# A change to a kernel

A Trainium2 kernel in raw Bass. Each change is traced through the code before it is run; then its result is given, and at the end why.

## The inputs

From the reference program:

~~~python
kernel_name = 'mk_adaln_d1_jaxref_r4_376f7b'
~~~

The reference program's inputs, by name, type and shape:

~~~text
L0_attn_x: float32 [1, 2048, 512]
L0_attn_Q_w: float32 [16, 512, 128]
L0_attn_Q_b: float32 [16, 128]
L0_attn_K_w: float32 [16, 512, 128]
L0_attn_K_b: float32 [16, 128]
L0_attn_V_w: float32 [16, 512, 128]
L0_attn_V_b: float32 [16, 128]
L0_attn_O_w: float32 [16, 128, 512]
L0_attn_O_b: float32 [512]
L0_ffn_Wr: float32 [512, 64]
L0_ffn_router_bias: float32 [64]
L0_ffn_Wg: float32 [64, 512, 128]
L0_ffn_Wu: float32 [64, 512, 128]
L0_ffn_Wd: float32 [64, 128, 512]
L0_ffn_Sg: float32 [2, 512, 512]
L0_ffn_Su: float32 [2, 512, 512]
L0_ffn_Sd: float32 [2, 512, 512]
L0_c: float32 [1, 512]
L0_wmod: float32 [512, 3072]
~~~

## The kernel

This version passes the check below. Parts that the changes do not touch are left out, as marked.

~~~python
from contextlib import ExitStack
import numpy as np
import concourse.bass as bass
from concourse import mybir
F32 = mybir.dt.float32
F32R = mybir.dt.float32r
BF16 = mybir.dt.bfloat16
F16 = mybir.dt.float16
I32 = mybir.dt.int32
U32 = mybir.dt.uint32
ALU = mybir.AluOpType
ACT = mybir.ActivationFunctionType
AX_X = mybir.AxisListType.X
P = 128
class SbufMap:
    def __init__(self, nc, at):
        self.nc, self.at = nc, at
    def place(self, name, shape, dtype):
        size = int(np.prod(shape[1:])) * (2 if dtype in (BF16, F16) else 4)
        t = self.nc.alloc_sbuf_tensor_at(name, list(shape), dtype, offset=self.at)
        self.at += (size + 31) // 32 * 32
        return t
def adaln_block(nc, x, Q_w, Q_b, K_w, K_b, V_w, V_b, O_w, O_b, Wr, router_bias, Wg, Wu, Wd, Sg, Su, Sd,
                c_in, wmod, out):
    _, S, D = x.shape
    H, _, DH = Q_w.shape
    E, _, HE = Wg.shape
    NS, _, HS = Sg.shape
    TOPK = 4
    CAP = 128
    NT = S // P
    DC = D // P
    QB = S // 512
    TB = 4
# ... lines 35 to 41 stand in the diff
    yb_dram = nc.dram_tensor("yb_dram", [E * CAP, D], F32, kind="Internal").ap()
    with ExitStack() as ctx:
        def sem(name):
            return ctx.enter_context(nc.semaphore(name))
# ... lines 46 to 52 stand in the diff
        base = (nc.sbuf_base + 63) // 64 * 64
        keep = SbufMap(nc, base)
        ident = keep.place("ident", [P, P], F32)
        causal = keep.place("causal", [P, TB * P], BF16)
        modT = keep.place("modT", [P, 6 * DC], F32)
        scale_a = keep.place("scale_a", [P, DC], F32)
        scale_b = keep.place("scale_b", [P, DC], F32)
        ga_bc = keep.place("ga_bc", [P, D], F32)
# ... lines 61 to 72 stand in the diff
        rinv = keep.place("rinv", [P, TB], F32)
        c_col = keep.place("c_col", [P, DC], F32)
        c_exp = keep.place("c_exp", [P, DC], F32)
        c_sig = keep.place("c_sig", [P, DC], F32)
# ... lines 77 to 105 stand in the diff
        p_hi16 = a.place("p_hi16", [P, QB, TB, 512], F16)
# ... lines 107 to 113 left out
        h_tmp = pre.place("h_tmp", [P, DC, 512], F32)
# ... lines 115 to 122 left out
        HH = TB
# ... lines 124 to 131 stand in the diff
        a_early = SbufMap(nc, w_at).place("a_early", [P, EARLY, HH, P], F32)
# ... lines 133 to 143 left out
        h2T_lo = SbufMap(nc, exps_at).place("h2T_lo", [P, DC, S], F32R)
# ... lines 145 to 151 stand in the diff
        h2_tmp = f.place("h2_tmp", [P, 512], F32)
# ... lines 153 to 223 left out
        raw_landed = [sem(f"raw_landed_{n}") for n in "qkv"]
        consts = sem("consts")
        c_step = sem("c_step")
        c_act = sem("c_act")
        mod_mm, mod_out = sem("mod_mm"), sem("mod_out")
        dve_step = sem("dve_step")
        pool_step = sem("pool_step")
        pool_waited, sp_waited, dve_waited = sem("pool_waited"), sem("sp_waited"), sem("dve_waited")
        tile_stat = sem("tile_stat")
# ... lines 233 to 241 stand in the diff
        rsum_scaled, rinv_ready = sem("rsum_scaled"), sem("rinv_ready")
# ... lines 243 to 245 left out
        at_ready, at_stored = sem("at_ready"), sem("at_stored")
# ... lines 247 to 269 left out
        xb_turned, xbT_ready = sem("xb_turned"), sem("xbT_ready")
# ... lines 271 to 277 stand in the diff
        NG = len(order)
# ... lines 279 to 281 left out
        def nth(kind, j, h):
            return h * NG + (G[kind, j] + 1)
# ... lines 284 to 287 left out
        def strips_before(j):
            return sum(units(i) for i in range(j))
# ... lines 290 to 301 left out
        NSTRIP = strips_before(QB)
# ... lines 303 to 311 left out
        TU = H // HH
# ... lines 313 to 331 left out
        SUMS = [strip[2], pv, gen[0], gen[1]]
# ... lines 333 to 344 left out
        def _(sp):
            def wait_alone(semaphore, value):
                sp.wait_ge(semaphore, value)
                sp.sem_inc(sp_waited, 1)
# ... lines 349 to 369 left out
            def load_weights(h):
                for n in range(3):
                    sp.wait_ge(w_split, h * 3 + (n + 1))
                    sp.dma_start(raw[n][:], w_dram[n][bass.ds(h + 1, 1)].rearrange("o p c d -> (o p) c d")
                                 ).then_inc(raw_landed[n], 16)
# ... lines 375 to 403 left out
            def store_at(h, j):
                wait_alone(at_ready, h * QB + (j + 2))
                sp.dma_start(at_dram[bass.ds(h, 1), :, 512 * j:512 * j + 512].rearrange("o p s -> (o p) s"), at_f[:]
                             ).then_inc(at_stored, 16)
            def stage(h, j, prev, nxt):
                if j == 0:
# ... lines 410 to 423 stand in the diff
                if hd < WOS:
                    sp.wait_ge(w_split, 3 * H)
                else:
                    sp.wait_ge(wo_split, hd - WOS + 1)
# ... lines 428 to 550 left out
        def _(pool):
            steps = [0]
            def link(ins):
                steps[0] += 1
                ins.then_inc(pool_step, 1)
                pool.wait_ge(pool_step, steps[0])
            def wait_alone(semaphore, value):
                pool.wait_ge(semaphore, value)
                pool.sem_inc(pool_waited, 1)
            link(nc.gpsimd.memset(ident[:], 0.0))
            nc.gpsimd.affine_select(out=ident[:], in_=ident[:], compare_op=ALU.not_equal, fill=1.0, base=0,
                                    pattern=[[-1, P]], channel_multiplier=1).then_inc(consts, 1)
            diagonal = causal[:, (TB - 1) * P:TB * P]
            link(nc.gpsimd.memset(causal[:], 0.0))
# ... lines 565 to 570 stand in the diff
                link(nc.gpsimd.tensor_scalar(veps[:, tiles], meanvar[:, tiles, 1], EPS, None, ALU.add))
                nc.gpsimd.tensor_tensor(rstd[:, tiles], veps[:, tiles], neghalf[:, tiles], ALU.pow
                                        ).then_inc(ln_rstd, 1)
            def ln_lo(b):
# ... lines 575 to 622 stand in the diff
                nc.gpsimd.tensor_tensor(wo_part(1, hd), wo_raw(hd), wo_part(0, hd).bitcast(F32), ALU.subtract
                                        ).then_inc(wo_split, 1)
            pool.wait_ge(ob_landed, 16)
            nc.gpsimd.tensor_tensor(gob[:], ga_bc[:], gob[:], ALU.mult).then_inc(gob_ready, 1)
# ... lines 627 to 652 left out
            with pool.Fori(0, E // EX) as g:
                for i in range(EX):
# ... lines 655 to 657 left out
                    nc.gpsimd.indirect_dma_start(
                        out=xb[:, i, :], out_offset=None, in_=n2_dram,
                        in_offset=bass.IndirectOffsetOnAxis(ap=tok_now[:, i:i + 1], axis=0)).then_inc(xb_landed[i], 16)
            for i in range(EX):
                pool.wait_ge(yb_stored[i], 16 * (E // EX + 1))
# ... lines 663 to 675 stand in the diff
            nc.scalar.activation(c_exp[:], c_col[:], ACT.Exp, scale=-1.0).then_inc(c_act, 1)
            def ln_modulate(b):
                for ch in range(DC):
                    act.wait_ge(ln_turned, DC * b + ch + 1)
# ... lines 680 to 709 stand in the diff
                    for g in range(min(j, prev[1]) + 1):
                        act.wait_ge(p_turned[slot_of(prev[1], g)], slot_turned(prev[1], g, prev[0]))
                act.wait_ge(rinv_ready, h * NT + (TB * j + t + 1))
                row = exps[:, t, 0:512 * (j + 1)].rearrange("p (g c) -> p g c", c=512)
                nc.scalar.activation(p_hi16[:, 0:j + 1, t, :], row, ACT.Copy, scale=rinv[:, t:t + 1]).then_inc(p_hi, 1)
            def attended(h, j):
                act.wait_ge(pv_group, summed(j, j, h))
                act.wait_ge(at_stored, h * (16 * QB) + 16 * (j + 1))
                act.wait_ge(at_scaled, h * 2 + 2)
# ... lines 719 to 737 stand in the diff
                    exp_row(h, j, 2)
                    exp_row(h, j, 3)
                    gen_hi_of("q", nxt[1], nxt[0])
                    gen_hi_of("k", nxt[1], nxt[0])
                    for t in range(TB):
                        probs_hi(h, j, prev, t)
                else:
                    probs_hi(h, j, prev, 0)
                    probs_hi(h, j, prev, 1)
                    exp_row(h, j, 2)
                    exp_row(h, j, 3)
                    probs_hi(h, j, prev, 2)
                    probs_hi(h, j, prev, 3)
                if prev is not None:
                    attended(*prev)
                if j == 0:
# ... lines 754 to 764 stand in the diff
# ... lines 765 to 772 left out
            with act.Fori(0, H - 1) as h:
# ... lines 774 to 780 stand in the diff
# ... lines 781 to 785 left out
            h, j, prev = H - 1, QB - 1, (H - 1, QB - 2)
# ... lines 787 to 895 left out
        def _(dve):
            steps = [0]
            def link(ins):
                steps[0] += 1
                ins.then_inc(dve_step, 1)
                dve.wait_ge(dve_step, steps[0])
# ... lines 902 to 928 left out
            def scale_of(first, dst):
                link(nc.vector.tensor_scalar(dst[:], modT[:, first:first + DC], 1.0, None, ALU.add))
                dve.sem_inc(mod_out, 1)
# ... lines 932 to 937 left out
            def gen_out_of(kind, j, h):
# ... lines 939 to 963 stand in the diff
                for ch in range(j + 1):
                    u = strips_before(j) + t * (j + 1) + ch
# ... lines 966 to 982 stand in the diff
                nc.vector.tensor_scalar(rsum_small[:, t:t + 1], rsum[:, t:t + 1], 1.0 / PSCALE, None, ALU.mult
                                        ).then_inc(rsum_scaled, 1)
                dve.wait_ge(rsum_scaled, n)
                nc.vector.reciprocal(rinv[:, t:t + 1], rsum_small[:, t:t + 1]).then_inc(rinv_ready, 1)
            def probs_lo(h, j, t):
                dve.wait_ge(p_hi, h * NT + (TB * j + t + 1))
# ... lines 989 to 998 stand in the diff
                if j == 1:
                    gen_out_of("v", 1, h)
                if j == 0:
                    row_inverse(h, j, 2)
                    row_inverse(h, j, 3)
                    gen_out_of("q", nxt[1], nxt[0])
                    gen_out_of("k", nxt[1], nxt[0])
                    probs_lo(h, j, 0)
                    probs_lo(h, j, 1)
                else:
                    probs_lo(h, j, 0)
# ... lines 1010 to 1015 stand in the diff
                    hn, jn = nxt
# ... lines 1017 to 1035 stand in the diff
            dve.wait_ge(mod_mm, 2)
# ... lines 1037 to 1049 stand in the diff
            gen_out_of("q", 0, 0)
# ... lines 1051 to 1056 left out
            dve.sem_inc(mod_out, 1)
            dve.wait_ge(mod_mm, 6)
# ... lines 1059 to 1071 stand in the diff
            with dve.Fori(0, H - 1) as h:
# ... lines 1073 to 1079 stand in the diff
                nc.vector.tensor_tensor(h2T_lo[:, ch, cols], h2_tmp[:], h2T_hi[:, ch, cols].bitcast(F32),
                                        ALU.subtract).then_inc(ln_split, 1)
# ... lines 1082 to 1107 left out
            def out_tile(i):
# ... lines 1109 to 1116 left out
                nc.vector.tensor_tensor(acc[:, i, :], o_tmp[:], acc[:, i, :], ALU.add).then_inc(o_summed, 1)
            h, j = H - 1, QB - 1
# ... lines 1119 to 1124 stand in the diff
            probs_lo(h, j, 0)
# ... lines 1126 to 1217 left out
                dve.wait_ge(dve_step, steps[0])
# ... lines 1219 to 1225 stand in the diff
                    nc.vector.max_index(idx[:, t, :], vals[:, t, :], scores[:, t, :]).then_inc(dve_step, 1)
# ... lines 1227 to 1308 left out
            def combine_beside(step):
                if step not in COMBINE:
                    return
# ... lines 1312 to 1318 stand in the diff
                    dve.sem_inc(gath_free, 1)
# ... lines 1320 to 1324 left out
        def _(pe):
# ... lines 1326 to 1344 left out
            def project(kind, j, h):
# ... lines 1346 to 1350 left out
                if j == 0:
                    pe.wait_ge(w_split, h * 3 + (n + 1))
                for ch in range(DC):
                    cols = slice(512 * j, 512 * j + 512)
# ... lines 1355 to 1370 stand in the diff
                    last = matmul3(o[:, 0:w], qT_hi[:, rows], qT_lo[:, rows], kT_hi[:, cols], kT_lo[:, cols],
                                   True, True)
                    last.then_inc(strip_done, 1)
            def sum_values(h, j):
                pe.wait_ge(at_ready, h * QB + (j + 1))
                pe.wait_ge(v_turned, h * (16 * QB) + 16 * (j + 1))
                for g in range(j + 1):
                    slot = slot_of(j, g)
                    pe.wait_ge(p_turned[slot], slot_turned(j, g, h))
                    for kt in range(TB):
                        t0 = kt if g == j else 0
                        out = pv[:, P * t0:512].rearrange("p (t q) -> p t q", q=P)
                        last = matmul3(out, v16[:, g, 0, kt, :], v16[:, g, 1, kt, :], pT[:, slot, 0, t0:TB, kt, :],
                                       pT[:, slot, 1, t0:TB, kt, :], g == 0 and kt == 0, g == j and kt == TB - 1)
                    last.then_inc(pv_group, 1)
            def ln2_turn(b, ch):
# ... lines 1387 to 1389 left out
                if b == QB - 1 and ch >= 2:
                    pe.wait_ge(ln_mod, n - 1)
                for t in range(TB):
# ... lines 1393 to 1418 stand in the diff
            pe.wait_ge(mod_landed[0], 16)
# ... lines 1420 to 1428 stand in the diff
            pe.wait_ge(mod_landed[2], 16)
            pe.wait_ge(mod_out, 1)
            mod_rows(pv, 0)
            pe.wait_ge(mod_out, 3)
# ... lines 1433 to 1440 stand in the diff
            stage(0, 0, None, (0, 1))
            with pe.Fori(0, H - 1) as h:
# ... lines 1443 to 1449 stand in the diff
                    sum_values(H - 1, QB - 1)
                if i >= GENS:
                    pe.wait_ge(o_out, i - GENS + 1)
# ... lines 1453 to 1643 left out
~~~

## The check

Each version is built for the chip and then run in the instruction-level simulator with its race detector on. The run must end, and the outputs must be finite and agree with the reference within bounds. A version can fail by a data race, a semaphore race, a deadlock, NaN or inf, wrong values, a read of memory that it has not written, or a refusal by the build. The simulator fills memory that was never written with NaN and refuses most reads of bytes that still belong to an earlier tile.

## Change 1, to the kernel above

~~~diff
--- before.py
+++ after.py
@@ -35,7 +35,10 @@
     SC = NS * HS // P
     EPS = 1e-5
     SCALE = float(DH) ** -0.5
-    MASKED = -1e5 / SCALE
+    MASKED = -1e36
+    H_TOP, W_TOP = 2.0 ** 6, 2.0 ** 9
+    S_TOP = H_TOP * W_TOP
+    LOGIT = SCALE * W_TOP * W_TOP / (S_TOP * S_TOP)
     assert DH == P and HE == P and D == 512 and CAP == P and S <= 2048
     n2_dram = nc.dram_tensor("n2_dram", [S, D], F32, kind="Internal").ap()
     at_dram = nc.dram_tensor("at_dram", [H, P, S], F32, kind="Internal").ap()
@@ -46,7 +49,7 @@
         def bank(name):
             return ctx.enter_context(nc.psum_tensor(name, [P, 512], F32))
         STRIPS, GENS, PTS = 4, 3, 4
-        PSCALE, VMOST = 2.0 ** 14, 2.0 ** 14
+        PSCALE = 2.0 ** 14
         strip = [bank(f"strip{i}") for i in range(STRIPS)]
         gen = [bank(f"gen{i}") for i in range(GENS)]
         pv = bank("pv")
@@ -61,12 +64,16 @@
         gb_bc = keep.place("gb_bc", [P, D], F32)
         biasT = keep.place("biasT", [P, 3 * H], F32)
         bias_now = keep.place("bias_now", [P, 3], F32)
+        logit_next = keep.place("logit_next", [P, 2], F32)
+        logit_now = keep.place("logit_now", [P, 2], F32)
+        bias_s = keep.place("bias_s", [P, 2], F32)
         stats = keep.place("stats", [P, NT, 6], F32)
         meanvar = keep.place("meanvar", [P, NT, 2], F32)
         rstd = keep.place("rstd", [P, NT], F32)
         veps = keep.place("veps", [P, NT], F32)
         neghalf = keep.place("neghalf", [P, NT], F32)
         cmax = keep.place("cmax", [P, TB, QB], F32)
+        cmin = keep.place("cmin", [P, TB, QB], F32)
         nbias = keep.place("nbias", [P, TB], F32)
         rsum = keep.place("rsum", [P, TB], F32)
         rsum_small = keep.place("rsum_small", [P, TB], F32)
@@ -77,29 +84,48 @@
         sc_col = keep.place("sc_col", [P, DC], F32)
         h_most = keep.place("h_most", [P, DC], F32)
         shift_most = keep.place("shift_most", [P, DC], F32)
-        h_most_bf = keep.place("h_most_bf", [P, DC], BF16)
         v_most = keep.place("v_most", [P, 1], F32)
-        v_scale = keep.place("v_scale", [P, 1], F32)
         at_scale = keep.place("at_scale", [P, 1], F32)
         at_bias = keep.place("at_bias", [P, 1], F32)
         a = SbufMap(nc, keep.at)
         hT_at = a.at
-        hT_hi = a.place("hT_hi", [P, DC, S], F32R)
-        hT_lo = a.place("hT_lo", [P, DC, S], F32R)
-        w_at = a.at
-        w_hi_t = [a.place(f"w{n}_hi", [P, DC, P], F32R) for n in "qkv"]
-        w_lo_t = [a.place(f"w{n}_lo", [P, DC, P], F32R) for n in "qkv"]
+        hT_hi = a.place("hT_hi", [P, DC, S], F16)
+        hT_lo = a.place("hT_lo", [P, DC, S], F16)
+        w_abs = a.place("w_abs", [P, 3, DC, P], BF16)
+        w_pair = a.place("w_pair", [P, 3, 2, P], BF16)
+        w_one = a.place("w_one", [P, 3, P], BF16)
+        b_diag = a.place("b_diag", [P, 3, P], BF16)
+        w_sum = a.place("w_sum", [P, 3, P], BF16)
+        h_rows = a.place("h_rows", [P, DC, P], BF16)
+        bound = a.place("bound", [P, 3, P], F32)
+        fac = a.place("fac", [P, 3, P], F32)
+        fac_tmp = a.place("fac_tmp", [P, 3, P], F32)
+        sizesT = a.place("sizesT", [P, 3 * H], F32)
+        sizes_now = a.place("sizes_now", [P, 3], F32)
+        ones_w = a.place("ones_w", [P, P], BF16)
+        h_bound = a.place("h_bound", [P, DC], F32)
+        h_part = a.place("h_part", [P, DC], F32)
+        mod_scale = a.place("mod_scale", [P, DC], F32)
+        mod_shift = a.place("mod_shift", [P, DC], F32)
+        qk_sum = a.place("qk_sum", [P, 1], F32)
+        qk_inv = a.place("qk_inv", [P, 1], F32)
+        fac_col = a.place("fac_col", [P, 3], F32)
+        assert a.at <= hT_at + 2 * DC * S * 4
+        a.at = w_at = hT_at + 2 * DC * S * 4
+        w_hi_t = [a.place(f"w{n}_hi", [P, DC, P], F16) for n in "qkv"]
+        w_lo_t = [a.place(f"w{n}_lo", [P, DC, P], F16) for n in "qkv"]
+        a.at = w_at + 6 * DC * P * 4
         raw = [a.place(f"w{n}_raw", [P, DC, P], F32) for n in "qkv"]
         kqv_at = a.at
-        kT_hi = a.place("kT_hi", [P, S], F32R)
-        kT_lo = a.place("kT_lo", [P, S], F32R)
-        qT_hi = a.place("qT_hi", [P, 512], F32R)
-        qT_lo = a.place("qT_lo", [P, 512], F32R)
-        v16_at = a.at
+        kT_hi = a.place("kT_hi", [P, S], F16)
+        kT_lo = a.place("kT_lo", [P, S], F16)
+        qT_hi = a.place("qT_hi", [P, 512], F16)
+        qT_lo = a.place("qT_lo", [P, 512], F16)
+        a.at = v16_at = kqv_at + 2 * (S + 512) * 4
         v16 = a.place("v16", [P, QB, 2, TB, P], F16)
         vT16 = a.place("vT16", [P, 2, 512], F16)
         at_f = a.place("at_f", [P, 512], F32)
-        wv_abs = a.place("wv_abs", [P, DC, P], BF16)
+        a.at += DC * P * 2
         exps_at = a.at
         exps = a.place("exps", [P, TB, S], F32)
         halves_at = a.at
@@ -124,8 +150,10 @@
         AUS, AFS = 4, 2
         WOS = len(raw)
         assert H == QB * DC and D == 512
+        wo = SbufMap(nc, hT_at).place("wo", [P, H, 2, D], F32R)
+        assert hT_at + H * 2 * D * 4 <= w_at
         def wo_part(part, hd):
-            return (hT_hi, hT_lo)[part][:, hd % DC, D * (hd // DC):D * (hd // DC) + D]
+            return wo[:, (hd + H // 2) % H, part, :]
         def wo_raw(hd):
             return raw[hd % WOS][:].rearrange("p c d -> p (c d)")
         EARLY = 6
@@ -145,7 +173,7 @@
         assert exps_at + DC * S * 4 <= halves_at
         assert halves_at + DC * S * 4 <= pT_at
         EX = 4
-        GATHS, GATHERS_OUT = 4, 3
+        GATHS = 4
         f = SbufMap(nc, w_at)
         n2 = f.place("n2", [P, 1, TB, D], F32)
         o_tmp = f.place("o_tmp", [P, D], F32)
@@ -233,9 +261,11 @@
         ln_stats, ln_rstd, ln_norm = sem("ln_stats"), sem("ln_rstd"), sem("ln_norm")
         ln_turned, ln_mod, ln_split = sem("ln_turned"), sem("ln_mod"), sem("ln_split")
         exps_clear = sem("exps_clear")
-        w_hi, w_split, bias_ready = sem("w_hi"), sem("w_split"), sem("bias_ready")
-        abs_ready, v_bound, at_scaled = sem("abs_ready"), sem("v_bound"), sem("at_scaled")
-        v_scaled_half, v_scaled, abs_half = sem("v_scaled_half"), sem("v_scaled"), sem("abs_half")
+        w_step, w_split, bias_ready = sem("w_step"), sem("w_split"), sem("bias_ready")
+        h_bounded, w_featured, abs_ready = sem("h_bounded"), sem("w_featured"), sem("abs_ready")
+        sum_step, w_summed, w_bounds, bound_out = sem("sum_step"), sem("w_summed"), sem("w_bounds"), sem("bound_out")
+        fac_step, fac_ready = sem("fac_step"), sem("fac_ready")
+        cols_ready, at_scaled = sem("cols_ready"), sem("at_scaled")
         gen_done, gen_hi, gen_out = sem("gen_done"), sem("gen_hi"), sem("gen_out")
         strip_done, strip_out = sem("strip_done"), sem("strip_out")
         row_logits, row_probs = sem("row_logits"), sem("row_probs")
@@ -271,7 +301,7 @@
         e_gu, e_silu, e_h = sem("e_gu"), sem("e_silu"), sem("e_h")
         e_down, yb_ready = sem("e_down"), sem("yb_ready")
         yb_stored = [sem(f"yb_stored{i}") for i in range(EX)]
-        g_landed = [[sem(f"g_landed{i}_{k}") for k in range(TOPK)] for i in range(GATHS)]
+        g_landed = [[sem(f"g_landed{i}_{k}") for k in range(2)] for i in range(GATHS)]
         gath_free, combined = sem("gath_free"), sem("combined")
         out_stored = sem("out_stored")
         order = [(kind, j) for j in range(QB) for kind in "qkv"]
@@ -410,14 +440,13 @@
                     turn_values(h, 0, h)
                 turn_first_rows(h, j)
                 turn_last_rows(h, j)
-                if j == 1:
-                    load_weights(h)
                 if prev is not None:
                     store_at(*prev)
                 if nxt is not None and nxt[1] > 1:
                     turn_values(*nxt, nxt[0])
             stage(0, 0, None, (0, 1))
             with sp.Fori(0, H - 1) as h:
+                load_weights(h)
                 for hh, j, prev, nxt in stages(h, False):
                     stage(hh, j, prev, nxt)
             def load_wo(hd):
@@ -565,6 +594,7 @@
             nc.gpsimd.affine_select(out=diagonal, in_=diagonal, compare_op=ALU.is_ge, fill=MASKED, base=0,
                                     pattern=[[-1, P]], channel_multiplier=1).then_inc(consts, 1)
             nc.gpsimd.memset(neghalf[:], -0.5).then_inc(consts, 1)
+            nc.gpsimd.memset(ones_w[:], 1.0).then_inc(consts, 1)
             def ln_scales(base, b):
                 pool.wait_ge(ln_stats, base + TB * b + TB)
                 tiles = slice(TB * b, TB * b + TB)
@@ -575,48 +605,80 @@
                 for ch in range(DC):
                     pool.wait_ge(ln_mod, DC * b + ch + 1)
                     cols = slice(512 * b, 512 * b + 512)
-                    nc.gpsimd.tensor_tensor(hT_lo[:, ch, cols], h_tmp[:, ch, :], hT_hi[:, ch, cols].bitcast(F32),
+                    nc.gpsimd.tensor_tensor(hT_lo[:, ch, cols], h_tmp[:, ch, :], hT_hi[:, ch, cols],
                                             ALU.subtract).then_inc(ln_split, 1)
-            def split_lo(n, h):
-                pool.wait_ge(w_hi, h * 3 + (n + 1))
-                nc.gpsimd.tensor_tensor(w_lo_t[n][:], raw[n][:], w_hi_t[n][:].bitcast(F32), ALU.subtract
-                                        ).then_inc(w_split, 1)
-            def value_weight_sizes(h):
-                wait_alone(w_hi, h * 3 + 3)
-                wait_alone(v_bound, h + 1)
-                nc.gpsimd.tensor_scalar(wv_abs[:], raw[2][:], 0.0, 2.0, ALU.max, ALU.mult).then_inc(abs_half, 1)
-                pool.wait_ge(abs_half, h + 1)
-                nc.gpsimd.tensor_tensor(wv_abs[:], wv_abs[:], raw[2][:], ALU.subtract).then_inc(abs_ready, 1)
+            def by_feature(n):
+                return nc.gpsimd.tensor_tensor(raw[n][:], raw[n][:], h_bound[:].unsqueeze(2).to_broadcast([P, DC, P]),
+                                               ALU.mult)
             def take_bias(h):
-                src = biasT[:].rearrange("p (n h) -> p n h", n=3)[:, :, bass.ds(h, 1)].rearrange("p n o -> p (n o)")
-                nc.gpsimd.tensor_copy(bias_now[:], src).then_inc(bias_ready, 1)
-            pool.sem_inc(v_bound, 1)
-            pool.wait_ge(consts, 3)
+                for now, src in ((bias_now, biasT), (sizes_now, sizesT)):
+                    rows = src[:].rearrange("p (n h) -> p n h", n=3)[:, :, bass.ds(h, 1)].rearrange("p n o -> p (n o)")
+                    ins = nc.gpsimd.tensor_copy(now[:], rows)
+                ins.then_inc(bias_ready, 1)
+            def sizes_of_bias(out):
+                return nc.gpsimd.tensor_tensor(out[:], ident[:].unsqueeze(1).to_broadcast([P, 3, P]),
+                                               sizes_now[:].unsqueeze(2).to_broadcast([P, 3, P]), ALU.mult)
+            def split(n, h):
+                wait_alone(fac_ready, h + 1)
+                nc.gpsimd.tensor_tensor(raw[n][:], raw[n][:], fac[:, n:n + 1, :].to_broadcast([P, DC, P]), ALU.mult
+                                        ).then_inc(w_step, 1)
+                wait_alone(w_step, h * 6 + (2 * n + 1))
+                nc.gpsimd.tensor_copy(w_hi_t[n][:], raw[n][:]).then_inc(w_step, 1)
+                wait_alone(w_step, h * 6 + (2 * n + 2))
+                nc.gpsimd.tensor_tensor(w_lo_t[n][:], raw[n][:], w_hi_t[n][:], ALU.subtract).then_inc(w_split, 1)
+            def prepare(h):
+                for n in range(3):
+                    wait_alone(raw_landed[n], h * 16 + 16)
+                    by_feature(n).then_inc(w_featured, 1)
+                wait_alone(at_scaled, h * 2 + 2)
+                wait_alone(cols_ready, h)
+                take_bias(h)
+                wait_alone(bias_ready, h + 1)
+                wait_alone(w_summed, h)
+                sizes_of_bias(b_diag).then_inc(sum_step, 1)
+                wait_alone(abs_ready, h + 1)
+                nc.gpsimd.tensor_tensor(w_pair[:], w_abs[:, :, 0:2, :], w_abs[:, :, 2:4, :], ALU.add).then_inc(sum_step, 1)
+                wait_alone(sum_step, h * 3 - 1)
+                nc.gpsimd.tensor_tensor(w_one[:], w_pair[:, :, 0, :], w_pair[:, :, 1, :], ALU.add).then_inc(sum_step, 1)
+                wait_alone(sum_step, h * 3)
+                wait_alone(w_bounds, h)
+                nc.gpsimd.tensor_tensor(w_sum[:], w_one[:], b_diag[:], ALU.add).then_inc(w_summed, 1)
+                wait_alone(gen_done, nth("v", QB - 1, h - 1))
+                for n in range(3):
+                    split(n, h)
+            pool.wait_ge(consts, 4)
             ln_scales(0, 0)
             pool.wait_ge(mod_out, 1)
-            nc.gpsimd.tensor_copy(bias_now[:], biasT[:].rearrange("p (n h) -> p n h", n=3)[:, :, 0]
-                                  ).then_inc(bias_ready, 1)
+            take_bias(0)
+            pool.wait_ge(bias_ready, 1)
+            sizes_of_bias(w_sum).then_inc(w_summed, 1)
             ln_scales(0, 1)
-            split_lo(0, 0)
-            split_lo(1, 0)
-            value_weight_sizes(0)
-            split_lo(2, 0)
+            pool.wait_ge(h_bounded, 1)
+            pool.wait_ge(abs_ready, 1)
+            for n in range(3):
+                by_feature(n).then_inc(w_featured, 1)
+            pool.wait_ge(w_featured, 3)
+            split(0, 0)
             ln_lo(0)
+            split(1, 0)
             ln_scales(0, 2)
             ln_scales(0, 3)
             ln_lo(1)
+            split(2, 0)
             ln_lo(2)
+            def clear_above(t):
+                rows = exps[:, t, :].rearrange("p (j c) -> p j c", j=QB)[:, :, (t + 1) * P:]
+                nc.gpsimd.memset(rows, 0.0).then_inc(exps_clear, 1)
+            pool.wait_ge(ln_turned, NT)
+            clear_above(0)
+            clear_above(1)
             ln_lo(3)
             pool.wait_ge(ln_split, NT)
-            nc.gpsimd.memset(exps[:], 0.0).then_inc(exps_clear, 1)
+            clear_above(2)
             with pool.Fori(0, H - 1) as h:
-                split_lo(0, h + 1)
-                split_lo(1, h + 1)
-                value_weight_sizes(h + 1)
-                split_lo(2, h + 1)
-                take_bias(h + 1)
+                prepare(h + 1)
             for hd in range(H):
-                pool.wait_ge(gen_done, nth("v", hd // DC, H - 1))
+                pool.wait_ge(gen_done, nth("v", 0 if hd < H // 2 else QB - 1, H - 1))
                 pool.wait_ge(wo_landed[hd % WOS], 16 * (hd // WOS + 1))
                 nc.gpsimd.tensor_copy(wo_part(0, hd), wo_raw(hd)).then_inc(wo_hi_ready, 1)
                 pool.wait_ge(wo_hi_ready, hd + 1)
@@ -663,13 +725,13 @@
             for t in range(NT):
                 pool.wait_ge(gath_free, t + 1)
                 for k in range(TOPK):
-                    n = t * TOPK + k - GATHERS_OUT
-                    if n >= 0:
-                        pool.wait_ge(g_landed[n // TOPK % GATHS][n % TOPK], 16 * (n // (TOPK * GATHS) + 1))
+                    n = 2 * t + k // 2 - 1
+                    if k % 2 == 0 and n >= 0:
+                        pool.wait_ge(g_landed[n // 2 % GATHS][n % 2], 32 * (n // (2 * GATHS) + 1))
                     nc.gpsimd.indirect_dma_start(
                         out=gath[t % GATHS][:, k, :], out_offset=None, in_=yb_dram,
                         in_offset=bass.IndirectOffsetOnAxis(ap=slot_u[:, t, k:k + 1], axis=0)
-                    ).then_inc(g_landed[t % GATHS][k], 16)
+                    ).then_inc(g_landed[t % GATHS][k // 2], 16)
         @block.scalar
         def _(act):
             act.wait_ge(c_landed, 16)
@@ -680,30 +742,33 @@
                     if b >= 1:
                         act.wait_ge(ln_split, DC * (b - 1) + ch + 1)
                     nc.scalar.activation(hT_hi[:, ch, 512 * b:512 * b + 512], strip[ch][:], ACT.Identity,
-                                         bias=modT[:, ch:ch + 1], scale=scale_a[:, ch:ch + 1])
+                                         bias=mod_shift[:, ch:ch + 1], scale=mod_scale[:, ch:ch + 1])
                     nc.scalar.activation(h_tmp[:, ch, :], strip[ch][:], ACT.Identity,
-                                         bias=modT[:, ch:ch + 1], scale=scale_a[:, ch:ch + 1]).then_inc(ln_mod, 1)
-            def split_hi(n):
-                nc.scalar.activation(w_hi_t[n][:], raw[n][:], ACT.Copy).then_inc(w_hi, 1)
+                                         bias=mod_shift[:, ch:ch + 1], scale=mod_scale[:, ch:ch + 1]).then_inc(ln_mod, 1)
+            def weight_sizes(h):
+                act.wait_ge(w_summed, h)
+                for n in range(3):
+                    act.wait_ge(w_featured, h * 3 + (n + 1))
+                    ins = nc.scalar.activation(w_abs[:, n], raw[n][:], ACT.Abs)
+                ins.then_inc(abs_ready, 1)
             def gen_hi_of(kind, j, h):
                 act.wait_ge(gen_done, nth(kind, j, h))
                 src = bank_of(kind, j)
                 if kind == "q":
-                    act.wait_ge(bias_ready, h + 1)
-                    ins = nc.scalar.activation(qT_hi[:], src[:], ACT.Identity, bias=bias_now[:, 0:1])
+                    act.wait_ge(cols_ready, h + 1)
+                    ins = nc.scalar.activation(qT_hi[:], src[:], ACT.Identity, bias=bias_s[:, 0:1])
                 elif kind == "k":
                     ins = nc.scalar.activation(kT_hi[:, 512 * j:512 * j + 512], src[:], ACT.Identity,
-                                               bias=bias_now[:, 1:2])
+                                               bias=bias_s[:, 1:2])
                 else:
-                    act.wait_ge(v_scaled, h + 1)
                     if not (isinstance(h, int) and h == 0 and j == 0):
                         act.wait_ge(v_turned, h * (16 * QB) + 16 * j)
-                    ins = nc.scalar.activation(vT16[:, 0, :], src[:], ACT.Copy, scale=v_scale[:, 0:1])
+                    ins = nc.scalar.activation(vT16[:, 0, :], src[:], ACT.Copy)
                 ins.then_inc(gen_hi, 1)
             def exp_row(h, j, t):
                 act.wait_ge(row_logits, h * NT + (TB * j + t + 1))
                 row = exps[:, t, 0:(TB * j + t + 1) * P]
-                nc.scalar.activation(row, row, ACT.Exp, bias=nbias[:, t:t + 1],
+                nc.scalar.activation(row, row, ACT.Exp, bias=nbias[:, t:t + 1], scale=logit_now[:, 0:1],
                                      accum_out=rsum[:, t:t + 1]).then_inc(row_probs, 1)
             def probs_hi(h, j, prev, t):
                 if t == 0 and prev is not None:
@@ -719,19 +784,13 @@
                 nc.scalar.activation(at_f[:], pv[:], ACT.Identity, bias=at_bias[:, 0:1], scale=at_scale[:, 0:1]
                                      ).then_inc(at_ready, 1)
             def take_at_scale(h):
-                act.wait_ge(v_scaled, h + 1)
+                act.wait_ge(cols_ready, h + 1)
                 act.wait_ge(bias_ready, h + 1)
                 act.wait_ge(at_ready, h * QB + 1)
-                nc.scalar.activation(at_scale[:], v_most[:], ACT.Copy, scale=1.0 / PSCALE).then_inc(at_scaled, 1)
+                nc.scalar.activation(at_scale[:], v_most[:], ACT.Copy, scale=W_TOP / (S_TOP * PSCALE)
+                                     ).then_inc(at_scaled, 1)
                 nc.scalar.activation(at_bias[:], bias_now[:, 2:3], ACT.Copy).then_inc(at_scaled, 1)
-            def stage(h, j, prev, nxt):
-                if nxt is not None and nxt[1] == 0:
-                    act.wait_ge(gen_out, nth("v", QB - 1, h) + GENS)
-                    for n in range(3):
-                        act.wait_ge(raw_landed[n], h * 16 + 32)
-                        if n == 2:
-                            act.wait_ge(abs_ready, h + 1)
-                        split_hi(n)
+            def stage(h, j, prev, nxt, weights=True):
                 exp_row(h, j, 0)
                 exp_row(h, j, 1)
                 if j == 0:
@@ -754,11 +813,15 @@
                     take_at_scale(h)
                     gen_hi_of("v", nxt[1], nxt[0])
                 elif nxt is not None:
-                    for kind in "qkv":
-                        gen_hi_of(kind, nxt[1], nxt[0])
+                    gen_hi_of("q", nxt[1], nxt[0])
+                    gen_hi_of("k", nxt[1], nxt[0])
+                    if j == 1 and weights:
+                        weight_sizes(h + 1)
+                    gen_hi_of("v", nxt[1], nxt[0])
             for n in range(3):
                 act.wait_ge(raw_landed[n], 16)
-                split_hi(n)
+                ins = nc.scalar.activation(w_abs[:, n], raw[n][:], ACT.Abs)
+            ins.then_inc(abs_ready, 1)
             act.sem_inc(at_ready, 1)
             act.sem_inc(at_stored, 16)
             act.wait_ge(mod_out, 2)
@@ -774,7 +837,7 @@
                 for hh, j, prev, nxt in stages(h, False):
                     stage(hh, j, prev, nxt)
             for hh, j, prev, nxt in stages(H - 1, True)[0:2]:
-                stage(hh, j, prev, nxt)
+                stage(hh, j, prev, nxt, weights=False)
             def take_a(u):
                 if u < EARLY:
                     act.wait_ge(a_early_landed[u], 16)
@@ -939,25 +1002,47 @@
                 src = bank_of(kind, j)
                 dve.wait_ge(gen_hi, nth(kind, j, h))
                 if kind == "q":
-                    ins = nc.vector.scalar_tensor_tensor(qT_lo[:], src[:], bias_now[:, 0:1], qT_hi[:].bitcast(F32),
-                                                         ALU.add, ALU.subtract)
+                    ins = nc.vector.scalar_tensor_tensor(qT_lo[:], src[:], bias_s[:, 0:1], qT_hi[:], ALU.add,
+                                                         ALU.subtract)
                 elif kind == "k":
                     cols = slice(512 * j, 512 * j + 512)
-                    ins = nc.vector.scalar_tensor_tensor(kT_lo[:, cols], src[:], bias_now[:, 1:2],
-                                                         kT_hi[:, cols].bitcast(F32), ALU.add, ALU.subtract)
+                    ins = nc.vector.scalar_tensor_tensor(kT_lo[:, cols], src[:], bias_s[:, 1:2], kT_hi[:, cols],
+                                                         ALU.add, ALU.subtract)
                 else:
-                    ins = nc.vector.scalar_tensor_tensor(vT16[:, 1, :], src[:], v_scale[:, 0:1], vT16[:, 0, :],
-                                                         ALU.mult, ALU.subtract)
+                    ins = nc.vector.tensor_tensor(vT16[:, 1, :], src[:], vT16[:, 0, :], ALU.subtract)
                 ins.then_inc(gen_out, 1)
-            def value_scale(h, src):
-                dve.wait_ge(v_bound, h + 2)
-                dve.wait_ge(at_scaled, h * 2 + 2)
-                nc.vector.tensor_scalar(v_most[:], src, 1e-30, 1.0 / VMOST, ALU.max, ALU.mult).then_inc(v_scaled_half, 1)
-                dve.wait_ge(v_scaled_half, h + 1)
-                nc.vector.reciprocal(v_scale[:], v_most[:]).then_inc(v_scaled, 1)
             def wait_alone(semaphore, value):
                 dve.wait_ge(semaphore, value)
                 dve.sem_inc(dve_waited, 1)
+            def factors(h, src):
+                wait_alone(w_bounds, h + 1)
+                nc.vector.tensor_scalar(bound[:], src, 1.0 / W_TOP, 1e-15, ALU.mult, ALU.add).then_inc(bound_out, 1)
+                wait_alone(bound_out, h + 1)
+                wait_alone(w_split, h * 3)
+                nc.vector.tensor_tensor(fac_tmp[:, 0, :], bound[:, 0, :], bound[:, 1, :], ALU.mult).then_inc(fac_step, 1)
+                for n in (0, 2):
+                    nc.vector.reciprocal(fac[:, n, :], bound[:, n, :])
+                wait_alone(fac_step, h * 5 + 1)
+                nc.vector.tensor_reduce(qk_sum[:], fac_tmp[:, 0, :], AX_X, ALU.add).then_inc(fac_step, 1)
+                wait_alone(fac_step, h * 5 + 2)
+                nc.vector.reciprocal(qk_inv[:], qk_sum[:]).then_inc(fac_step, 1)
+                for n, sign in enumerate((1.0, -1.0)):
+                    nc.vector.tensor_scalar(logit_next[:, n:n + 1], qk_sum[:], sign * LOGIT, None, ALU.mult)
+                wait_alone(fac_step, h * 5 + 3)
+                nc.vector.tensor_scalar(fac[:, 1, :], bound[:, 0, :], qk_inv[:, 0:1], None, ALU.mult
+                                        ).then_inc(fac_ready, 1)
+            def factor_columns(h):
+                wait_alone(fac_ready, h + 1)
+                nc.vector.tensor_tensor(fac_tmp[:], fac[:], ident[:].unsqueeze(1).to_broadcast([P, 3, P]), ALU.mult
+                                        ).then_inc(fac_step, 1)
+                wait_alone(fac_step, h * 5 + 4)
+                nc.vector.tensor_reduce(fac_col[:], fac_tmp[:], AX_X, ALU.add).then_inc(fac_step, 1)
+                nc.vector.tensor_copy(logit_now[:], logit_next[:])
+                wait_alone(fac_step, h * 5 + 5)
+                wait_alone(bias_ready, h + 1)
+                wait_alone(at_scaled, h * 2 + 2)
+                nc.vector.scalar_tensor_tensor(bias_s[:], bias_now[:, 0:2], H_TOP, fac_col[:, 0:2], ALU.mult, ALU.mult)
+                nc.vector.reciprocal(v_most[:], fac_col[:, 2:3]).then_inc(cols_ready, 1)
             def score_row(h, j, t):
                 if j == 1:
                     dve.wait_ge(p_lo, h * NT + (t + 1))
@@ -966,17 +1051,17 @@
                     w = 512 if ch < j else (t + 1) * P
                     if ch < j:
                         dve.wait_ge(strip_done, h * NSTRIP + (u + 1))
-                        nc.vector.tensor_scalar(exps[:, t, 512 * ch:512 * ch + w], strip[u % STRIPS][:, 0:w], SCALE,
+                        nc.vector.tensor_scalar(exps[:, t, 512 * ch:512 * ch + w], strip[u % STRIPS][:, 0:w], 1.0,
                                                 None, ALU.mult, ALU.max, accum_out=cmax[:, t, ch:ch + 1]
                                                 ).then_inc(strip_out, 1)
                     else:
                         wait_alone(strip_done, h * NSTRIP + (u + 1))
                         nc.vector.tensor_tensor_reduce(exps[:, t, 512 * ch:512 * ch + w], strip[u % STRIPS][:, 0:w],
-                                                       causal[:, TB * P - w:TB * P], SCALE, -3e38, ALU.add, ALU.max,
+                                                       causal[:, TB * P - w:TB * P], 1.0, -3e38, ALU.add, ALU.max,
                                                        cmax[:, t, ch:ch + 1]).then_inc(strip_out, 1)
                 dve.wait_ge(strip_out, h * NSTRIP + (STRIPS + u + 1))
-                nc.vector.tensor_reduce(nbias[:, t:t + 1], cmax[:, t, 0:j + 1], AX_X, ALU.max, negate=True
-                                        ).then_inc(row_logits, 1)
+                nc.vector.tensor_scalar(cmin[:, t, 0:j + 1], cmax[:, t, 0:j + 1], logit_now[:, 1:2], None, ALU.mult,
+                                        ALU.min, accum_out=nbias[:, t:t + 1]).then_inc(row_logits, 1)
             def row_inverse(h, j, t):
                 n = h * NT + (TB * j + t + 1)
                 dve.wait_ge(row_probs, n)
@@ -989,10 +1074,12 @@
                 row = exps[:, t, 0:512 * (j + 1)].rearrange("p (g c) -> p g c", c=512)
                 nc.vector.scalar_tensor_tensor(p_lo16[:, 0:j + 1, t, :], row, rinv[:, t:t + 1], p_hi16[:, 0:j + 1, t, :],
                                                ALU.mult, ALU.subtract).then_inc(p_lo, 1)
-            def stage(h, j, nxt):
+            def stage(h, j, nxt, weights=True):
                 score_row(h, j, 0)
                 score_row(h, j, 1)
                 row_inverse(h, j, 0)
+                if j == QB - 1:
+                    gen_out_of("v", QB - 1, h)
                 score_row(h, j, 2)
                 row_inverse(h, j, 1)
                 score_row(h, j, 3)
@@ -1010,6 +1097,8 @@
                     row_inverse(h, j, 2)
                     probs_lo(h, j, 1)
                     row_inverse(h, j, 3)
+                    if j == QB - 1:
+                        factor_columns(h + 1)
                 probs_lo(h, j, 2)
                 probs_lo(h, j, 3)
                 if nxt is not None:
@@ -1017,19 +1106,21 @@
                     if j > 0:
                         gen_out_of("q", jn, hn)
                         gen_out_of("k", jn, hn)
-                    if jn == 0:
-                        value_scale(hn, pv[:, 0:1])
-                    if jn != 1:
+                    if j == 2 and weights:
+                        factors(h + 1, bounds)
+                    if jn in (0, 2):
                         gen_out_of("v", jn, hn)
             def ln_stat_of(b):
                 dve.wait_ge(x_landed[b], 16)
                 ln_stat(0, b, x_sb)
+            bounds = strip[STRIPS - 1][:, 0:3 * P].rearrange("p (n d) -> p n d", n=3)
             def normalise_x(b):
                 if b >= 2:
                     dve.wait_ge(ln_turned, DC * (b - 2) + DC)
                 ln_normalise(0, b, x_sb, n1[:, b % 2])
             dve.wait_ge(mod_mm, 1)
-            nc.vector.tensor_copy(biasT[:], pv[:, 0:3 * H]).then_inc(mod_out, 1)
+            link(nc.vector.tensor_copy(biasT[:], pv[:, 0:3 * H]))
+            nc.vector.scalar_tensor_tensor(sizesT[:], biasT[:], -1.0, biasT[:], ALU.mult, ALU.max).then_inc(mod_out, 1)
             ln_stat_of(0)
             ln_stat_of(1)
             normalise_x(0)
@@ -1037,13 +1128,21 @@
             columns(0, gen[0])
             dve.wait_ge(mod_mm, 3)
             columns(DC, gen[1])
-            scale_of(DC, scale_a)
+            link(nc.vector.tensor_scalar(scale_a[:], modT[:, DC:2 * DC], 1.0, None, ALU.add))
+            link(nc.vector.scalar_tensor_tensor(h_most[:], scale_a[:], -1.0, scale_a[:], ALU.mult, ALU.max))
+            link(nc.vector.scalar_tensor_tensor(shift_most[:], modT[:, 0:DC], -1.0, modT[:, 0:DC], ALU.mult, ALU.max))
+            link(nc.vector.scalar_tensor_tensor(h_bound[:], h_most[:], float(D) ** 0.5, shift_most[:], ALU.mult, ALU.add))
+            link(nc.vector.tensor_scalar(h_bound[:], h_bound[:], 1e-30, None, ALU.max))
+            link(nc.vector.reciprocal(h_part[:], h_bound[:]))
+            nc.vector.scalar_tensor_tensor(mod_scale[:], h_part[:], H_TOP, scale_a[:], ALU.mult, ALU.mult)
+            link(nc.vector.scalar_tensor_tensor(mod_shift[:], h_part[:], H_TOP, modT[:, 0:DC], ALU.mult, ALU.mult))
+            dve.sem_inc(mod_out, 1)
+            nc.vector.tensor_copy(h_rows[:], h_bound[:].unsqueeze(2).to_broadcast([P, DC, P])).then_inc(h_bounded, 1)
             dve.sem_inc(gen_out, GENS)
             dve.sem_inc(at_scaled, 2)
             normalise_x(1)
-            link(nc.vector.scalar_tensor_tensor(h_most[:], scale_a[:], -1.0, scale_a[:], ALU.mult, ALU.max))
-            link(nc.vector.scalar_tensor_tensor(shift_most[:], modT[:, 0:DC], -1.0, modT[:, 0:DC], ALU.mult, ALU.max))
-            link(nc.vector.scalar_tensor_tensor(h_most_bf[:], h_most[:], float(D) ** 0.5, shift_most[:], ALU.mult, ALU.add))
+            factors(0, gen[2][:, 0:3 * P].rearrange("p (n d) -> p n d", n=3))
+            factor_columns(0)
             ln_stat_of(2)
             ln_stat_of(3)
             normalise_x(2)
@@ -1059,13 +1158,12 @@
             columns(4 * DC, gen[2])
             scale_of(4 * DC, scale_b)
             gen_out_of("k", 0, 0)
-            value_scale(0, gen[2][:, 0:1])
             dve.wait_ge(mod_mm, 7)
             gate(pv[:], gb_bc)
             gen_out_of("v", 0, 0)
             dve.wait_ge(mod_out, 5)
             dve.wait_ge(ln_split, NT)
-            dve.wait_ge(exps_clear, 1)
+            dve.wait_ge(exps_clear, TB - 1)
             dve.sem_inc(strip_out, STRIPS)
             dve.sem_inc(pv_group, GROUPS)
             stage(0, 0, (0, 1))
@@ -1073,7 +1171,7 @@
                 for hh, j, prev, nxt in stages(h, False):
                     stage(hh, j, nxt)
             for hh, j, prev, nxt in stages(H - 1, True)[0:2]:
-                stage(hh, j, nxt)
+                stage(hh, j, nxt, weights=False)
             def ln2_lo(b, ch):
                 dve.wait_ge(ln_mod, NT + DC * b + ch + 1)
                 cols = slice(512 * b, 512 * b + 512)
@@ -1119,6 +1217,7 @@
             score_row(h, j, 0)
             score_row(h, j, 1)
             row_inverse(h, j, 0)
+            gen_out_of("v", QB - 1, h)
             score_row(h, j, 2)
             row_inverse(h, j, 1)
             score_row(h, j, 3)
@@ -1219,7 +1318,7 @@
             def route_experts(s):
                 m = tiles_of(s)
                 if s == 0:
-                    dve.wait_ge(consts, 6)
+                    dve.wait_ge(consts, 7)
                     link(nc.vector.tensor_copy(iota_f[:], iota_i[:]))
                 for t in range(half * s, half * s + half):
                     steps[0] += 1
@@ -1312,7 +1411,8 @@
                 dve.wait_ge(down_out, OUT_AFTER + step // (SC - AFTER0) * TB)
                 for t in COMBINE[step]:
                     for k in range(TOPK):
-                        dve.wait_ge(g_landed[t % GATHS][k], (t // GATHS + 1) * 16)
+                        if k % 2 == 0:
+                            dve.wait_ge(g_landed[t % GATHS][k // 2], (t // GATHS + 1) * 32)
                         link(nc.vector.scalar_tensor_tensor(acc[:, t, :], gath[t % GATHS][:, k, :], w_top[:, t, k:k + 1],
                                                             acc[:, t, :], ALU.mult, ALU.add))
                     dve.sem_inc(combined, 1)
@@ -1355,16 +1455,16 @@
                     last = matmul3(o[:], w_hi_t[n][:, ch, :], w_lo_t[n][:, ch, :],
                                    hT_hi[:, ch, cols], hT_lo[:, ch, cols], ch == 0, ch == DC - 1)
                 last.then_inc(gen_done, 1)
-            def value_bound(h, o):
-                pe.wait_ge(abs_ready, h + 1)
-                for ch in range(DC):
-                    last = nc.tensor.matmul(o, wv_abs[:, ch, :], h_most_bf[:, ch:ch + 1], start=ch == 0,
-                                            stop=ch == DC - 1)
-                last.then_inc(v_bound, 1)
-            def score(h, j):
+            def weight_bounds(h, o):
+                pe.wait_ge(w_summed, h + 1)
+                nc.tensor.matmul(o[:, 0:3 * P], ones_w[:], w_sum[:].rearrange("p n d -> p (n d)"), start=True, stop=True
+                                 ).then_inc(w_bounds, 1)
+            def score(h, j, weights=True):
                 pe.wait_ge(gen_out, nth("k", j, h) + GENS)
                 for n, (t, ch, w) in enumerate(score_units(j)):
                     u = strips_before(j) + n
+                    if j == QB - 1 and n == STRIPS - 1 and weights:
+                        pe.wait_ge(bound_out, h + 2)
                     pe.wait_ge(strip_out, h * NSTRIP + (u + 1))
                     o = strip[u % STRIPS]
                     rows, cols = slice(P * t, P * t + P), slice(512 * ch, 512 * ch + w)
@@ -1393,26 +1493,23 @@
                     last = nc.tensor.transpose(ln2_bank(b, ch)[:, P * t:P * t + P], n2[:, 0, t, P * ch:P * ch + P],
                                                ident[:])
                 last.then_inc(ln_turned, 1)
-            def stage(h, j, prev, nxt):
-                score(h, j)
+            def stage(h, j, prev, nxt, weights=True):
+                score(h, j, weights)
                 if j == 0:
                     project("q", *reversed(nxt))
                     project("k", *reversed(nxt))
                 if prev is not None:
-                    hp, jp = prev
-                    if jp == QB - 1:
-                        pe.wait_ge(v_scaled, hp + 2)
-                    sum_values(hp, jp)
+                    sum_values(*prev)
+                if j == 2 and weights:
+                    pe.wait_ge(strip_out, h * NSTRIP + (STRIPS + strips_before(3)))
+                    weight_bounds(h + 1, strip[STRIPS - 1])
                 if nxt is not None:
                     hn, jn = nxt
                     if j > 0:
                         project("q", jn, hn)
                         project("k", jn, hn)
-                    if jn == 0:
-                        pe.wait_ge(at_ready, hn * QB)
-                        value_bound(hn, pv[:, 0:1])
                     project("v", jn, hn)
-            pe.wait_ge(consts, 3)
+            pe.wait_ge(consts, 4)
             pe.wait_ge(rows_landed, 48)
             nc.tensor.transpose(pv[:, 0:3 * H], bias_rows[:], ident[0:3 * H, 0:3 * H]).then_inc(mod_mm, 1)
             pe.wait_ge(c_step, 1)
@@ -1420,9 +1517,18 @@
             mod_rows(gen[0], 0)
             mod_rows(gen[1], 1)
             ln_turn(0)
+            pe.wait_ge(h_bounded, 1)
+            pe.wait_ge(abs_ready, 1)
+            for ch in range(DC):
+                nc.tensor.matmul(gen[2][:, 0:3 * P].rearrange("p (n d) -> p n d", n=3), h_rows[:, ch, :],
+                                 w_abs[:, :, ch, :], start=ch == 0, stop=False)
+            pe.wait_ge(w_summed, 1)
+            nc.tensor.matmul(gen[2][:, 0:3 * P], ones_w[:], w_sum[:].rearrange("p n d -> p (n d)"), start=False,
+                             stop=True).then_inc(w_bounds, 1)
             ln_turn(1)
             project("q", 0, 0)
             pe.wait_ge(mod_landed[1], 16)
+            pe.wait_ge(bound_out, 1)
             mod_rows(gen[2], 2)
             ln_turn(2)
             project("k", 0, 0)
@@ -1433,8 +1539,6 @@
             mod_rows(gen[2], 1)
             ln_turn(3)
             pe.wait_ge(mod_out, 5)
-            value_bound(0, gen[2][:, 0:1])
-            pe.wait_ge(v_scaled, 1)
             project("v", 0, 0)
             pe.wait_ge(mod_landed[3], 16)
             mod_rows(pv, 2)
@@ -1443,7 +1547,7 @@
                 for hh, j, prev, nxt in stages(h, False):
                     stage(hh, j, prev, nxt)
             for hh, j, prev, nxt in stages(H - 1, True):
-                stage(hh, j, prev, nxt)
+                stage(hh, j, prev, nxt, weights=False)
             pe.wait_ge(gen_out, NG * H + GENS)
             for i in range(NT):
                 if i == 2:
~~~

### Trace

1. Hunks in order.
- MASKED becomes -1e36. H_TOP, W_TOP and LOGIT are new, and VMOST goes.
- New keep tiles: logit_next, logit_now, bias_s, cmin.
- hT, w, kT and qT become F16. Scratch (w_abs to fac_col) sits in the freed half of hT.
- wo overlays hT with rotated slots. GATHERS_OUT goes.
- New semaphores appear, and g_landed has two per slot.
- SP: load_weights moves to the loop top.
- Pool: ones_w, in-place feature scaling, prepare, split and clear_above. Gathers are paired.
- ACT: mod_scale/mod_shift, weight_sizes, exp with a pointer scale.
- DVE: factors, factor_columns, a later gen_out of v3, cmin.
- PE: weight_bounds in strip[3], and a first bound in gen[2].

2. Algebra. Does the scale cancel? h is multiplied by H_TOP/h_bound and w by h_bound*fac. fac_q is 1/bound_q and fac_k is bound_q/qk_sum, so their product is 1/qk_sum. The logit is SCALE*qk_sum/H_TOP^2 times the strip. LOGIT = SCALE*2^18/2^30 = SCALE/2^12, which matches. at_scale = v_most*W_TOP/(S_TOP*PSCALE) = v_most/(64*PSCALE), also right. bias_s carries H_TOP*fac.

3. Range. |h'| <= 64 and the weight column sum is <= 512, bias included, so projections stay <= 32768, below the fp16 maximum. Rounding of the bf16 sums stays inside a factor of two. For k, bound_q*bound_k/qk_sum <= 1. The 1e-15 floor keeps the reciprocals finite. A mask of -1e36 fits bf16; times a positive scale it drives exp to 0 unless that scale is extremely small. nbias is the min of -scale*cmax, the negated row maximum.

4. Space in the hT half, with S=2048, DC=4 and H=16. F16 hi and lo take 32768 bytes of 65536. Scratch adds 3072+1536+3*768+1024+3*1536, about 12.5 KiB, plus small tiles, so the assert holds. wo is 16*4096 = 65536 and fits exactly.

5. Can wo overwrite live scratch? hd 0..7 use slots 8..15, beginning at w_abs; hd=2 covers bytes 8192..12287 of the scratch, which hold fac and fac_tmp. Pool waits only `gen_done, nth("v", 0, H - 1)`, and PE may reach that while DVE is still before factor_columns(H-1). That looks like a race. However, Pool also waits wo_landed, and SP defines load_wo after its loop, whose last stage is (H-1, 0). Turning those rows needs probabilities whose rinv DVE produces after factor_columns(H-1). The exact waits of turn_first_rows are left out, but they must follow p_hi of that stage. hd >= 8 covers hT itself and waits for the last v projection.

6. Pool counts. consts: ident, causal, neghalf and ones give 4, and DVE's later wait moves from 6 to 7. prepare(1): w_summed is 1 from the setup. b_diag and w_pair bring sum_step to 2 = 3-1, and w_one brings it to 3. split raises w_step by 2, six per head, so waits 6h+1 and 6h+2 for n=0 match. For h=15 the waits start at 91 after 90 increments. Pool's w_bounds wait h covers PE's read of the old w_sum.

7. raw. by_feature writes it in place, ACT waits w_featured, and Pool waits abs_ready before split rewrites it. Setup takes Abs of the unscaled weights, and Pool waits abs_ready 1 before scaling; PE multiplies h_rows in instead. ACT's next write of w_abs waits w_featured 4, which lies behind raw_landed, w_split, fac_ready and w_bounds 1, so the setup matmuls have finished.

8. DVE factors. fac_step goes 1,2,3, then 4,5 in factor_columns, five per head. Each same-engine read has a wait: qk_sum at 2, qk_inv at 3, fac after fac_ready, fac_tmp at 4, fac_col at 5. logit_next precedes the fac_ready instruction in the queue. logit_now is copied in stage 3 after row_inverse 3, when row_probs shows every exp of the head done. Its next reader follows a wait on a later strip_out. Overwriting fac waits w_split 3h.

9. bias_now and v_most. prepare(h) waits at_scaled 2h+2; setup gives 2 and take_at_scale(h-1) completes 2h+2. cols_ready h covers DVE's read. factor_columns(h+1) waits at_scaled 2h+4, which follows take_at_scale(h), so v_most is not overwritten early. ACT's q bias waits cols_ready h+1.

10. strip[3]. PE waits all strips through j=2 (4+8+12=24) and writes the bounds. DVE waits w_bounds and increments bound_out. Stage 3 has u=24+n, so n=3 is the first reuse of strip[3]; its wait is bound_out h+2, met by the setup's 1 plus h+1 increments. In setup gen[2] is protected by bound_out 1 before mod_rows.

11. Cycle through prepare? SP loads at the loop top once w_split of head h is full. Pool features, ACT takes sizes in stage 1, Pool sums, PE bounds in stage 2, DVE factors in stage 2. Pool's gen_done v3 comes from PE project v after weight_bounds, then split releases project q of head h+1 in stage 3. Nothing points backwards.

12. Delayed gen_out of v3. SP may sit at the end of stage 2 until DVE passes row_inverse 0 of stage 3. That needs ACT exp_row 0 and strips; ACT's attended in stage 2 needs, of SP's stores, only that of (h,0), issued in SP stage 1. PE's score needs gen_out k3, issued before. The order q3,k3,v3 is kept, and the hand-written last stage also has the call.

13. Setup progress. DVE normalise_x(1) needs ln_scales(0,1), which Pool issues before waiting for h_bounded and abs_ready. PE computes bounds before ln_turn(1), so project q can get w_split 1. Pool's wait ln_turned 16 follows ln_lo(1), which lets ACT free strips for ln_turn(3).

14. clear_above. It clears only columns above the diagonal of each chunk for t=0,1,2; the rest is written by score before probs reads 512*(j+1) columns. exps_clear reaches 3. The first two clears wait ln_turned rather than ln_split. x and n1 are finished by then; h_tmp may still be read, and its address is in left-out lines. This remains open.

15. Gathers. Each semaphore takes two DMAs, and waits ask the full 32 per round, which matches the Trainium skill's DMA page: only the full count means landed. n=2t+k//2-1 indexes the previous pair. A slot's next round waits for gath_free.

16. Operand rules. The new matmuls pair bf16 with bf16 over 384 columns in one bank. Pool touches no PSUM. DVE's new instructions take at most one tensor input from PSUM. Semaphores: ten new, about as many removed plus eight gathers fewer.

17. Weighing. No printed line yields a failure. The riskiest access is wo over fac and fac_tmp, closed by wo_landed behind SP's loop; the clear beside h_tmp is second and rests on unseen placement. The forecast is a pass.

Verdict before the run: it passes the check (chance of passing: 75 in 100).

### Result

The version passed the check. It also gave the right result on a Trainium2 chip.

## Why change 1 passed

A near version read memory that it had not written, or went out of bounds:

~~~text
RuntimeError: Attempt to read data for sbuf tensor exps_118 (id: 75) accessed memory that's potentially conflicting with
  - n1_122 (line 20, 
~~~

From that version to this one:

~~~diff
--- before.py
+++ after.py
@@ -261,4 +261,5 @@
         ln_stats, ln_rstd, ln_norm = sem("ln_stats"), sem("ln_rstd"), sem("ln_norm")
         ln_turned, ln_mod, ln_split = sem("ln_turned"), sem("ln_mod"), sem("ln_split")
+        exps_clear = sem("exps_clear")
         w_step, w_split, bias_ready = sem("w_step"), sem("w_split"), sem("bias_ready")
         h_bounded, w_featured, abs_ready = sem("h_bounded"), sem("w_featured"), sem("abs_ready")
@@ -666,5 +667,13 @@
             split(2, 0)
             ln_lo(2)
+            def clear_above(t):
+                rows = exps[:, t, :].rearrange("p (j c) -> p j c", j=QB)[:, :, (t + 1) * P:]
+                nc.gpsimd.memset(rows, 0.0).then_inc(exps_clear, 1)
+            pool.wait_ge(ln_turned, NT)
+            clear_above(0)
+            clear_above(1)
             ln_lo(3)
+            pool.wait_ge(ln_split, NT)
+            clear_above(2)
             with pool.Fori(0, H - 1) as h:
                 prepare(h + 1)
@@ -1155,4 +1164,5 @@
             dve.wait_ge(mod_out, 5)
             dve.wait_ge(ln_split, NT)
+            dve.wait_ge(exps_clear, TB - 1)
             dve.sem_inc(strip_out, STRIPS)
             dve.sem_inc(pv_group, GROUPS)
~~~

Score writes only `w = 512 if ch < j else (t + 1) * P` columns of each chunk, yet `probs_hi` reads `exps[:, t, 0:512 * (j + 1)]` whole. For t = 0, 1, 2 the columns from (t + 1) * 128 to 511 of chunk j are read in the first head before any score writes them.

`clear_above` writes exactly those columns in all four chunks. `dve.wait_ge(exps_clear, TB - 1)`, with TB - 1 = 3, holds the first scores back until all three clears are done; ACT's reads follow through `row_logits`. Row t = 3 has w = 512 and needs no clear.

The near version lacks the semaphore, the three memsets and that wait. Its message says a read of `exps_118` met memory potentially conflicting with `n1_122`: likely the `probs_hi` or `probs_lo` read of columns still owned by n1. The deciding rule is the checker's, shown in the message. `pool.wait_ge(ln_turned, NT)` keeps the clears behind the transposes that read n1.

These columns never enter the sum: `t0 = kt if g == j else 0` skips the blocks above the diagonal. That the near version would give right values on a chip is therefore likely, but not run.

The trace in hindsight. The forecast was right. Step 14 decided it: three clears cover what score leaves unwritten, 3 increments meet `TB - 1`. Its open doubt about h_tmp is settled by the pass, for the checker and the run made.

Step 16 is false in "about as many removed": ten semaphores are new, five go (w_hi, v_bound, v_scaled_half, v_scaled, abs_half); with eight gather semaphores fewer, the net is three fewer.

Step 5's closing, repeated in step 17, rests on left-out lines (wo loads, turn_first_rows), and part of step 12 does too. Step 17 ranked the wo overlay as riskiest; the near version shows the unwritten columns of exps were where it broke.

To carry over. When a change narrows or removes a clear of a buffer laid over earlier tiles, compare the columns each reader takes with those the writers fill on the first trip, and check that the clear waits for the old tile's readers and is waited for by the new ones.
